# A change to a kernel

A Trainium2 kernel in raw Bass. Each change is traced through the code before it is run; then its result is given, and at the end why.

## The inputs

From the reference program:

~~~python
kernel_name = 'mk_flamingo_gated_d2_seqx_r4_7ecab4'
~~~

The reference program's inputs, by name, type and shape:

~~~text
x: float32 [16, 112, 256]
ctx_1024: float32 [16, 375, 256]
mask_BxSxS2_ff1: float32 [16, 112, 375]
mask_BxS2_bk0: bool [16, 375]
g_xattn: float32 [2]
g_ffn: float32 [2]
L0_xattn_Wq: float32 [256, 256]
L0_xattn_bq: float32 [256]
L0_xattn_Wk: float32 [256, 256]
L0_xattn_bk: float32 [256]
L0_xattn_Wv: float32 [256, 256]
L0_xattn_bv: float32 [256]
L0_ffn_Wg: float32 [8, 256]
L0_ffn_We: float32 [8, 256, 256]
L0_ffn_be: float32 [8, 256]
L1_xattn_g1: float32 [256]
L1_xattn_b1: float32 [256]
L1_xattn_g2: float32 [256]
L1_xattn_b2: float32 [256]
L1_xattn_Wq: float32 [256, 1024]
L1_xattn_Wkv: float32 [256, 2048]
L1_xattn_Wout: float32 [1024, 256]
L1_ffn_W1: float32 [8, 256, 1024]
L1_ffn_b1: float32 [8, 1024]
L1_ffn_W2: float32 [8, 512, 256]
L1_ffn_b2: float32 [8, 256]
L1_ffn_Wr: float32 [256, 8]
L1_ffn_br: float32 [8]
~~~

## The kernel

This version passes the check below. Parts that the changes do not touch are left out, as marked.

~~~python
from contextlib import ExitStack
import concourse.bass as bass
from concourse import mybir
ALU = mybir.AluOpType
ACT = mybir.ActivationFunctionType
F32 = mybir.dt.float32
F16 = mybir.dt.float16
U32 = mybir.dt.uint32
U8 = mybir.dt.uint8
I32 = mybir.dt.int32
AXIS_X = mybir.AxisListType.X
B = 16
T = 112
C = 375
D = 256
KT = D // 128
E = 8
H = 16
EPS = 1e-5
HI, LO = 0, 1
PASSES = ((HI, HI), (HI, LO), (LO, HI))
D0 = D // H
KB0, NB0 = 125, 3
SCALE0 = D0 ** -0.5
GROUPS = 4
# ... lines 26 to 36 left out
WN = W1N + W2N
# ... lines 38 to 41 left out
def need(eng, sem, per, batch, count, met=None):
    need_all(eng, met, (sem, per, batch, count))
def need_all(eng, met, *conditions):
    values = [(sem, batch * per + count) for sem, per, batch, count in conditions]
    values = [(sem, v) for sem, v in values if not isinstance(v, int) or v > 0]
    if met and any(not isinstance(v, int) for _, v in values):
        values = [(sem, v if isinstance(v, int) else eng.to_reg(v)) for sem, v in values]
        eng.wait_ge(*met)
    for sem, v in values:
        eng.wait_ge(sem, v)
# ... lines 52 to 68 left out
    return isinstance(b, int) and b == 0
def early(b, n):
    return isinstance(b, int) and b < n
# ... lines 72 to 78 stand in the diff
        bank = lambda name: ctx.enter_context(nc.psum_tensor("a_" + name, [128, 512], F32))
# ... lines 80 to 87 stand in the diff
        WE = E * D // (H // 2)
        next_f = sb("next_f", [128, next_w_dram.shape[1]], F32)
# ... lines 90 to 100 stand in the diff
        gates = sb("gates", [128, 4], F32)
        tanhs = sb("tanhs", [128, 4], F32)
        blank = sb("blank", [BLANK // 8, 8 * ROW], F32)
        x_in = sb("x_in", [T, D], F32)
        ctx_f = sb("ctx_f", [128, KT, C], F32)
        ctx_s = sb("ctx_s", [128, 2, KT, C], F16)
        keep = [sb(f"keep{i}", [T, C], F32) for i in range(2)]
        bns = sb("bns", [T, 6], F32)
        mv = sb("mv", [T, 2], F32)
        var = sb("var", [T, 1], F32)
# ... lines 111 to 121 stand in the diff
        top = sb("top", [T, RING], F32)
        sums = [sb(f"sums{i}", [T, H], F32) for i in range(2)]
        pT = sb("pT", [128, RING, 2, NB0, 128], F16)
        x_res = sb("x_res", [T, D], F32)
        o_lo = sb("o_lo", [T, H, D0], F32)
# ... lines 127 to 129 left out
        o_f = sb("o_f", [T, H, D0], F32)
        o_n = sb("o_n", [T, H, D0], F32)
# ... lines 132 to 153 left out
        x2 = sb("x2", [T, D], F32)
        ps_s = [bank(f"ps_s{i}") for i in range(2)]
# ... lines 156 to 161 left out
        s_const = sem("const")
        s_wk = sem("wk")
        s_wq = sem("wq")
        s_wv = sem("wv")
        s_wload = sem("wload")
        s_nload = sem("nload")
        s_nhi = sem("nhi")
        s_nlo = sem("nlo")
# ... lines 170 to 176 stand in the diff
        s_wehi = sem("wehi")
        s_welo = sem("welo")
# ... lines 179 to 189 left out
        s_item = sem("item")
        s_ihi = sem("ihi")
# ... lines 192 to 199 stand in the diff
        s_tr = sem("tr")
        s_phi = sem("phi")
# ... lines 202 to 206 left out
        s_on = sem("on")
# ... lines 208 to 220 left out
        s_x2 = sem("x2")
        s_store = sem("store")
# ... lines 223 to 229 stand in the diff
        PSLOT = {0: [P_K], 1: [P_K + 1], 2: [P_XT], 4: [P_Q], 5: [P_V], 6: [P_V + 1], 7: [P_V + 2]}
        DSLOT = {7: [D_XT], 8: [D_GATE], 9: [D_PAIRS[0]], 10: [D_PAIRS[1]], 11: [D_CWT], 12: [D_PAIRS[2]],
# ... lines 232 to 238 stand in the diff
        ps_i = (ps_p[0], ps_p[1], ps_p[2])
        ps_d = (ps_p[1], ps_p[2], ps_p[0])
        block = ctx.enter_context(nc.Block())
# ... lines 242 to 252 stand in the diff
            sp.dma_start(gates[:, 2:4], g_ffn.partition_broadcast(128)).then_inc(s_setup, 16)
            sp.wait_ge(s_zero, 1)
# ... lines 255 to 261 left out
            def load_mask(c, par):
                need_all(sp, settled, (s_max, H, c - 1, 0), (s_keep, 1, c, 0))
                sp.dma_start(keep[par][:, :], mask[c]).then_inc(s_mload, 16)
# ... lines 265 to 281 stand in the diff
            def clear_rows(b):
                if ahead(b, 2):
                    sp.dma_start(xs_dram[bass.ds(b * BLANK, BLANK), :].rearrange("(p j) r -> p (j r)", j=8), blank[:, :]).then_inc(s_cleared, 16)
                elif ahead(b, 1):
                    sp.dma_start(xs_dram[DUMMY:DUMMY + SLOTS, :], blank[:, 0:ROW]).then_inc(s_cleared, 16)
            def body(b, par):
                if ahead(b, 1):
# ... lines 289 to 308 stand in the diff
            sp.wait_ge(s_store, 16 * B)
            sp.wait_ge(s_cleared, 16 * (B - 1))
            sp.wait_ge(s_nlo, H)
        @block.gpsimd
        def _(pool):
# ... lines 314 to 319 left out
            def split_context(c):
                need_all(pool, settled, (s_cload, 16, c, 16), (s_item, PI, c, 0))
                pool.tensor_copy(ctx_s[:, HI, :, :], ctx_f[:, :, :]).then_inc(s_csplit, 1)
                need(pool, s_csplit, 2, c, 1)
                pool.tensor_tensor(ctx_s[:, LO, :, :], ctx_f[:, :, :], ctx_s[:, HI, :, :], ALU.subtract).then_inc(s_csplit, 1)
# ... lines 325 to 332 left out
                deviation(c, s_stats1, s_var1, s_rstd1, mv1, var1, rstd1)
            def mask_bias(c, par):
# ... lines 335 to 344 stand in the diff
                need(pool, s_rsumt, 1, c, 1)
                need(pool, s_oread, 1, c, 1)
                pool.tensor_tensor(o_n[:, :, :], o_f[:, :, :], rsum_t[:, :].unsqueeze(2).to_broadcast([T, H, D0]), ALU.mult).then_inc(s_on, 1)
# ... lines 348 to 351 left out
            def experts_low(n):
                pool.wait_ge(s_wehi, n + 1)
                cols = slice(n * WE, (n + 1) * WE)
                pool.tensor_tensor(we_s[:, LO, :, cols], we_f[:, :, cols], we_s[:, HI, :, cols], ALU.subtract).then_inc(s_welo, 1)
            def next_low(n):
                pool.wait_ge(s_nhi, n + 1)
                cols = slice(n * NEXT, (n + 1) * NEXT)
                pool.tensor_tensor(next_w[:, LO, cols], next_f[:, cols], next_w[:, HI, cols], ALU.subtract).then_inc(s_nlo, 1)
            def sum_experts(c, alone=True):
# ... lines 361 to 370 left out
                pool.tensor_tensor(x2[:, :], acc_odd[:, :], acc[:, :], ALU.add).then_inc(s_x2, 1)
            def body(b, par):
                if ahead(b, 1):
# ... lines 374 to 377 left out
                if ahead(b, 1):
                    mask_bias(b + 1, 1 - par)
                    split_queries(b + 1)
                if ahead(b, 2):
                    split_context(b + 2)
                if not first(b):
                    sum_experts(b - 1, ahead(b, 2))
                if first(b):
                    for n in range(H // 2):
                        experts_low(n)
            split_context(0)
            mask_bias(0, 0)
            deviation_x(0)
            split_queries(0)
            split_context(1)
            pool.wait_ge(s_setup, NSETUP)
            pool.tensor_copy(be_s[:, HI, :], be_f[:, :]).then_inc(s_besplit, 1)
            pool.wait_ge(s_besplit, 1)
            pool.tensor_tensor(be_s[:, LO, :], be_f[:, :], be_s[:, HI, :], ALU.subtract).then_inc(s_besplit, 1)
# ... lines 397 to 402 left out
        def _(pe):
            def product(out, sta, mov):
                for k in range(KT):
                    for n, (a, m) in enumerate(PASSES):
                        last = pe.matmul(out, sta(a, k), mov(m, k), start=(k == 0 and n == 0),
                                         stop=(k == KT - 1 and n == 2))
                return last
# ... lines 410 to 413 left out
            def item(c, par, k):
                ps = ps_i[k % 3]
                if k < 3 and isinstance(c, int) and c < 3:
                    need(pe, s_ifree, PI, c, 0)
                elif k < 3:
                    need(pe, s_dfree, DI, c - 2, k - 2)
                else:
                    need(pe, s_ifree, PI, c, k - 2)
# ... lines 422 to 425 left out
                elif P_K <= k < P_Q:
                    j = k - P_K
                    pe_wait_weights(c, 1)
                    need(pe, s_csplit, 2, c, 2)
                    last = product(ps[:, 0:C], lambda a, t: wk_s[:, a, t, j * 128:(j + 1) * 128],
                                   lambda a, t: ctx_s[:, a, t, :])
                elif k == P_Q:
# ... lines 433 to 440 stand in the diff
                    pe_wait_weights(c, 3)
                    last = product(ps[0:KB0, 0:D], lambda a, t: ctx_s[:, a, t, j * KB0:(j + 1) * KB0],
                                   lambda a, t: wv_s[:, a, t, :])
                last.then_inc(s_item, 1)
            def ditem(c, k):
# ... lines 446 to 448 left out
                elif ahead(c, 2):
                    need(pe, s_ifree, PI, c + 2, P_V + 1 + k)
# ... lines 451 to 454 left out
                elif k == D_GATE:
                    need(pe, s_dhi, 2, c, 1)
                    need(pe, s_dfree, DI, c, D_XT + 1)
                    last = product(ps[0:T, 0:E], lambda a, t: x1T[:, a, t, :], lambda a, t: wg_s[:, a, t, :])
# ... lines 459 to 461 left out
                elif k == D_BIAS:
# ... lines 463 to 466 left out
                    for n, (a, m) in enumerate(PASSES):
                        last = pe.matmul(ps[0:T, 0:D], cwT[:, a, :], be_s[:, m, :], start=(n == 0), stop=(n == 2))
                else:
                    j = D_PAIRS.index(k)
                    if first(c):
                        pe.wait_ge(s_welo, H // 2)
                    last = product(ps[0:T, :], lambda a, t: x1T[:, a, t, :],
# ... lines 474 to 488 stand in the diff
                for j in range(NB0):
                    last = pe.transpose(ps_t[h % 2][0:KB0, j * T:(j + 1) * T],
                                        prob[:, h % RING, j * KB0:(j + 1) * KB0], ident[0:T, 0:T])
                last.then_inc(s_tr, 1)
            def values(b, par, h):
                need(pe, s_phi, H, b, h + 1)
                need(pe, s_plo, H, b, h + 1)
                if h == 0:
                    need(pe, s_oread, 1, b, 0)
                    need(pe, s_ihi, 6, b, 6)
                    need(pe, s_ifree, PI, b, PI)
                for j in range(NB0):
                    for part in (HI, LO):
                        last = pe.matmul(ps_o[:, 32 * h:32 * h + 32], pT[0:KB0, h % RING, part, j, :],
                                         v_s[par][0:KB0, j, h, :, :], start=(h == 0 and j == 0 and part == HI),
                                         stop=(j == NB0 - 1 and part == LO), skip_group_check=True)
# ... lines 505 to 511 left out
            def body(b, par):
                for s in range(H):
# ... lines 514 to 521 left out
                    if ahead(b, 1):
# ... lines 523 to 528 left out
            for k in range(PI):
                if k == P_XT:
                    pe.wait_ge(s_const, 48)
# ... lines 532 to 537 left out
        def _(act):
            def item(c, par, k):
                ps = ps_i[k % 3]
# ... lines 541 to 555 stand in the diff
                    need(act, s_pv, H, c - 1, 0)
                    act.activation(v_s[par][0:KB0, j, :, HI, :],
                                   ps[0:KB0, 0:D].rearrange("p (h d) -> p h d", h=H), ACT.Copy).then_inc(s_ihi, 1)
            def ditem(c, k):
# ... lines 560 to 565 left out
                elif k in D_PAIRS:
# ... lines 567 to 571 left out
                    act.activation(scaled[j % 2][:, :], ps_d[k % 3][0:T, D:2 * D], ACT.Identity,
                                   scale=cw[:, 2 * j + 1:2 * j + 2]).then_inc(s_scaled, 1)
            def exps(b, par, h):
                need(act, s_max, H, b, h + 1)
                act.activation(prob[:, h % RING, :], prob[:, h % RING, :], ACT.Exp, bias=top[:, h % RING:h % RING + 1],
# ... lines 577 to 582 left out
            def out_lo(c):
                need(act, s_pv, H, c, H)
                act.activation(o_lo[:, :, :], ps_o[0:T, :].rearrange("p (h s d) -> p h s d", h=H, s=2)[:, :, LO, :], ACT.Copy).then_inc(s_olo, 1)
# ... lines 586 to 588 left out
            def load_next(col):
                act.wait_ge(s_welo, H // 2)
                act.dma_start(next_f[:, bass.ds(col, NLOAD)], next_w_dram[:, bass.ds(col, NLOAD)]).then_inc(s_nload, 16)
            def next_high(n):
                if n == 0:
                    act.wait_ge(s_nload, 16 * 8)
                act.activation(next_w[:, HI, n * NEXT:(n + 1) * NEXT], next_f[:, n * NEXT:(n + 1) * NEXT], ACT.Copy).then_inc(s_nhi, 1)
# ... lines 596 to 598 left out
            def body(b, par):
                for s in range(H):
                    if ahead(b, 1):
                        for k in PSLOT.get(s - 1, []):
                            if k != P_Q:
# ... lines 604 to 618 left out
                    if not ahead(b, 2) and (s >= H // 2) == ahead(b, 1):
# ... lines 620 to 625 left out
                        c, _, h = heads(s, 2, b, par)
                        phi(c, h)
                    if ahead(b, 1) and P_Q in PSLOT.get(s - 1, []):
# ... lines 629 to 639 stand in the diff
            for k in range(PI):
                item(0, 0, k)
# ... lines 642 to 651 left out
        def _(dve):
# ... lines 653 to 659 left out
            def norm_x(c):
                need(dve, s_rstd, 1, c, 1)
                need(dve, s_item, PI, c, 0)
                dve.tensor_scalar(xn[:, :], x_in[:, :], mv[:, 0:1], rstd[:, 0:1], ALU.subtract, ALU.mult).then_inc(s_xn, 1)
            def norm_x1(c):
                need(dve, s_rstd1, 1, c, 1)
                need(dve, s_ditem, DI, c, 0)
                dve.tensor_scalar(xn1[:, :], x1[:, :], mv1[:, 0:1], rstd1[:, 0:1], ALU.subtract, ALU.mult).then_inc(s_xn1, 1)
            def item(c, par, k):
# ... lines 669 to 672 left out
                if k == P_XT:
                    dve.tensor_tensor(xT[:, LO, :, :], ps[:, 0:KT * T].rearrange("p (t n) -> p t n", t=KT), xT[:, HI, :, :], ALU.subtract).then_inc(s_ifree, 1)
                elif k < P_Q:
                    j = k - P_K
                    dve.scalar_tensor_tensor(k_s[:, LO, j, :], ps[:, 0:C], bk_c[:, j:j + 1], k_s[:, HI, j, :],
                                             ALU.add, ALU.subtract).then_inc(s_ifree, 1)
                else:
                    j = k - P_V
                    dve.tensor_tensor(v_s[par][0:KB0, j, :, LO, :],
                                      ps[0:KB0, 0:D].rearrange("p (h d) -> p h d", h=H),
                                      v_s[par][0:KB0, j, :, HI, :], ALU.subtract).then_inc(s_ifree, 1)
# ... lines 684 to 687 left out
            def plo(b, h):
                need(dve, s_phi, H, b, h + 1)
                dve.tensor_tensor(pT[0:KB0, h % RING, LO, :, 0:T],
                                  ps_t[h % 2][0:KB0, 0:NB0 * T].rearrange("p (j n) -> p j n", j=NB0),
                                  pT[0:KB0, h % RING, HI, :, 0:T], ALU.subtract).then_inc(s_plo, 1)
# ... lines 693 to 705 left out
            def ditem(c, k):
                ps = ps_d[k % 3]
                if k == D_XT:
                    need(dve, s_dhi, 2, c, 1)
                    dve.tensor_tensor(x1T[:, LO, :, :], ps[:, 0:KT * T].rearrange("p (t n) -> p t n", t=KT), x1T[:, HI, :, :], ALU.subtract).then_inc(s_dfree, 1)
# ... lines 711 to 713 left out
                elif k == D_CWT:
                    need(dve, s_dhi, 2, c, 2)
                    dve.tensor_tensor(cwT[:, LO, :], ps[:, 0:T], cwT[:, HI, :], ALU.subtract).then_inc(s_dfree, 1)
# ... lines 717 to 731 left out
            def rank_experts(c):
# ... lines 733 to 738 left out
                dve.tensor_tensor(gap[:, :], best[:, 1:2], best[:, 0:1], ALU.subtract).then_inc(s_route, 1)
# ... lines 740 to 754 left out
            def body(b, par):
                for s in range(H):
# ... lines 757 to 759 left out
                    if ahead(b, 1):
# ... lines 761 to 775 left out
                    if ahead(b, 1) and s == 0:
                        moments_x(b + 1)
                    if ahead(b, 1) and s == 1:
                        norm_x(b + 1)
                    if not first(b):
                        if s == 9:
                            rank_experts(b - 1)
                        if s == 5:
# ... lines 784 to 791 stand in the diff
                dve.tensor_tensor(wqkv[:, LO, :, lo:hi], wqkv_f[:, :, lo:hi], wqkv[:, HI, :, lo:hi], ALU.subtract).then_inc(s_wlo, 1)
                if n == 0:
                    stats_x(0)
                    moments_x(0)
# ... lines 796 to 801 stand in the diff
            for k in range(PI):
                item(0, 0, k)
# ... lines 804 to 817 left out
IT = INNER // 128
NK = C + T
NKP = 488
WKV, WQ, WOUT = KT * 2 * INNER, KT * INNER, IT * D
# ... lines 822 to 826 left out
def phase_attention_large_heads(nc, ctx_tok, mask, g_xattn, g_ffn, g1, b1, g2, b2, wr, br, consts, w_s,
                                x2_dram, acc_dram, xs_dram, w_all, w_dram, b2_all, ones, cum, s_rows, head, s_head,
                                ident_h, s_ident, b1_f):
    with ExitStack() as ctx:
        sb = lambda name, shape, dt: ctx.enter_context(nc.sbuf_tensor("b_" + name, shape, dt))
        sem = lambda name: ctx.enter_context(nc.semaphore("b_" + name))
        bank = lambda name: ctx.enter_context(nc.psum_tensor("b_" + name, [128, 512], F32))
# ... lines 834 to 837 left out
        wq_s = w_s[:, :, WKV:WKV + WQ].rearrange("p s (k n) -> p s k n", k=KT)
# ... lines 839 to 859 left out
        q_s = [sb(f"q_s{i}", [128, 2, IT, T], F16) for i in range(2)]
        k_s = [sb(f"k_s{i}", [128, 2, IT, NK], F16) for i in range(2)]
# ... lines 862 to 896 left out
        both = sb("both", [T, E], F16)
        order = sb("order", [T, T], F32)
        before = sb("before", [T, T], F16)
# ... lines 900 to 907 left out
        ps_s = [bank(f"ps_s{i}") for i in range(3)]
# ... lines 909 to 929 left out
        s_ihi = sem("ihi")
        s_ifree = sem("ifree")
        s_score = sem("score")
# ... lines 933 to 957 left out
        s_row = sem("row")
# ... lines 959 to 964 left out
        ITEMS = [("k", 0), ("k", 1), ("k", 2), ("k", 3), ("q", 0), ("k", 4), ("q", 1), ("k", 5), ("k", 6), ("k", 7)]
        ITEMS += [("v", n) for n in range(2 * NB1)]
        P_V, PI = ITEMS.index(("v", 0)), len(ITEMS)
# ... lines 968 to 981 left out
        XSLOT = {1: ("h", 0), 2: ("r", 0), 3: ("q", 0), 4: ("q", 1), 6: ("h", 1), 8: ("n", 0), 9: ("h", 2), 10: ("n", 1), 11: ("n", 2),
# ... lines 983 to 995 left out
        def _(sp):
            settled = (s_zero, 8)
            def load_tokens(c):
                need(sp, s_norm, 2, c, 0, settled)
                sp.dma_start(ctx_t[:, :, :], ctx_tok[c].rearrange("(j p) d -> p j d", p=KB0)).then_inc(s_cload, 16)
                sp.dma_start(x2_t[:, :], x2_dram[c]).then_inc(s_xload, 16)
# ... lines 1002 to 1004 left out
            def residual(c):
                need(sp, s_hfree, HI_, c, 0, settled)
                sp.dma_start(x_res[:, :], x2_dram[c]).then_inc(s_rload, 16)
# ... lines 1008 to 1038 left out
        def _(pool):
            pool.memset(neg_half[:, :], -0.5).then_inc(s_zero, 1)
            pool.memset(mv[:, :, :], 0.0).then_inc(s_zero, 1)
            for i in range(2):
                pool.memset(tok_s[i][:, :, :, NK:NKP], 0.0).then_inc(s_zero, 1)
                pool.memset(keep[i][:, C:NK], 0.0).then_inc(s_zero, 1)
# ... lines 1045 to 1061 left out
            def mask_bias(c, par):
                need_all(pool, settled, (s_mload, 16, c, 16), (s_max, H, c - 1, 0))
                pool.tensor_scalar(keep[par][:, 0:C], keep_u[:, :], -1.0, MASKED, ALU.add, ALU.mult).then_inc(s_keep, 1)
            def split_tokens(c, par, k):
# ... lines 1066 to 1069 left out
                else:
                    pool.tensor_copy(tok_s[par][(slice(None), HI) + cols], tok_f[(slice(None),) + cols]).then_inc(s_tsplit, 1)
                    need(pool, s_tsplit, 6, c, 2 * k + 1)
                pool.tensor_tensor(tok_s[par][(slice(None), LO) + cols], tok_f[(slice(None),) + cols],
                                   tok_s[par][(slice(None), HI) + cols], ALU.subtract).then_inc(s_tsplit, 2 if first(c) else 1)
            def low_half(b, h):
                need(pool, s_hi, H, b, h + 1, settled)
                pool.tensor_tensor(halves[:, h % TURN, LO, 0:NK], prob[:, h % RING, 0:NK], halves[:, h % TURN, HI, 0:NK],
                                   ALU.subtract).then_inc(s_lo[1], 1)
# ... lines 1079 to 1086 left out
            def second_bias():
# ... lines 1088 to 1097 left out
                pool.tensor_tensor(b2_s[:, LO, :], b2_f[:, :], b2_s[:, HI, :], ALU.subtract).then_inc(s_b2, 1)
                pool.wait_ge(s_b2, 3)
                pool.dma_start(w_dram[:, 0:2, 2 * WN:SW], b2_s[:, :, :]).then_inc(s_bstore, 16)
            def load_chunk(par, j, pair):
                q = 2 * par + j
                pool.dma_start(wch_f[j][:, :], w_all[pair][:, q * CH:(q + 1) * CH]).then_inc(s_wchload[j], 16)
            def split_chunk(b, par, j):
# ... lines 1105 to 1108 left out
                pool.tensor_tensor(wch_s[j][:, LO, :], wch_f[j][:, :], wch_s[j][:, HI, :], ALU.subtract).then_inc(s_wch, 1)
# ... lines 1110 to 1116 left out
            def rows(c):
# ... lines 1118 to 1122 left out
                for n in range(2):
                    pair = xr[n][:, 0:D].bitcast(F16)
                    pool.tensor_tensor(pair[:, D:2 * D], xn3[:, :], pair[:, 0:D], ALU.subtract).then_inc(s_row, 1)
# ... lines 1126 to 1154 left out
            def send_rows(c):
# ... lines 1156 to 1158 left out
                for n in range(2):
                    pool.indirect_dma_start(xs_dram, bass.IndirectOffsetOnAxis(ap=slot[:, n:n + 1], axis=0), xr[n][:, :], None).then_inc(s_rows, 16)
# ... lines 1161 to 1206 left out
            pool.tensor_tensor(wr_s[:, LO, :, :], wr_f[:, :, :], wr_s[:, HI, :, :], ALU.subtract).then_inc(s_wsplit, 1)
# ... lines 1208 to 1228 left out
        def _(pe):
            def product(out, sta, mov, tiles=KT):
                for k in range(tiles):
                    for n, (a, m) in enumerate(PASSES):
                        last = pe.matmul(out, sta(a, k), mov(m, k), start=(k == 0 and n == 0),
                                         stop=(k == tiles - 1 and n == 2))
                return last
            def item(c, par, k):
                ps = product_bank(k)
                kind, n = ITEMS[k]
# ... lines 1239 to 1251 left out
                else:
                    j, half = n // 2, n % 2
                    keys = slice(j * KB1, j * KB1 + rows_of(j))
# ... lines 1255 to 1285 left out
            def lend(b, par, s):
                kind, k = XSLOT[s]
# ... lines 1288 to 1309 left out
            def scores(b, par, pair):
# ... lines 1311 to 1314 left out
                for n, (a, m) in enumerate(PASSES):
                    for half in range(2):
                        rows = slice(64 * half, 64 * half + 64)
                        last = pe.matmul(ps_s[(2 * pair + half) % 3][0:T, 0:NK], q_s[par][rows, a, pair, :], k_s[par][rows, m, pair, :],
                                         start=(n == 0), stop=(n == 2))
                last.then_inc(s_score, 1)
# ... lines 1321 to 1358 left out
            for c, items in ((0, range(4)), (1, range(4, PI))):
# ... lines 1360 to 1362 left out
                for k in items:
                    if ITEMS[k][0] == "q":
                        pe.wait_ge(s_nfree, 2 * NI)
                        pe.wait_ge(s_ifree, ITEMS.index(("q", 0)) + ITEMS[k][1])
# ... lines 1367 to 1382 left out
        def _(act):
            def item(c, par, k):
                ps = product_bank(k)
                kind, n = ITEMS[k]
                need(act, s_item, PI, c, k + 1)
                if kind == "k":
                    act.activation(k_s[par][:, HI, n, :], ps[:, 0:NK], ACT.Copy).then_inc(s_ihi, 1)
                elif kind == "q":
                    act.activation(q_s[par][:, HI, 4 * n:4 * n + 4, :], ps[:, 0:4 * T].rearrange("p (j n) -> p j n", j=4), ACT.Copy).then_inc(s_ihi, 1)
                else:
# ... lines 1393 to 1395 left out
                    act.activation(v_s[par][0:r, HI, j, half * 512:(half + 1) * 512], ps[0:r, :], ACT.Copy).then_inc(s_ihi, 1)
# ... lines 1397 to 1407 left out
            def normalise(c):
# ... lines 1409 to 1413 left out
                act.activation(x2_n[:, :], x2_t[:, :], ACT.Identity, bias=shift[0:T, NB0:NB0 + 1], scale=rstd[0:T, NB0:NB0 + 1]).then_inc(s_norm, 1)
            def nitem(c, k):
# ... lines 1416 to 1418 left out
                if k < N_L:
                    act.activation(tok_f[:, k, 0:C], ps_x[:, 0:C], ACT.Identity, bias=affine[:, 1, k:k + 1], scale=affine[:, 0, k:k + 1]).then_inc(s_nfree, 1)
# ... lines 1421 to 1431 left out
            def body(b, par):
                for s in range(H):
# ... lines 1434 to 1442 left out
                    kind, k = XSLOT.get(s - 1, ("", 0))
# ... lines 1444 to 1470 left out
            for k, cols in enumerate(TOK):
                act.wait_ge(s_nfree, k + 1)
                act.activation(tok_s[0][(slice(None), HI) + cols], tok_f[(slice(None),) + cols], ACT.Copy).then_inc(s_thi, 1)
# ... lines 1474 to 1490 left out
        def _(dve):
# ... lines 1492 to 1503 left out
            def item(c, par, k):
                ps = product_bank(k)
                kind, n = ITEMS[k]
                need(dve, s_ihi, PI, c, k + 1)
                if kind == "k":
                    dve.tensor_tensor(k_s[par][:, LO, n, :], ps[:, 0:NK], k_s[par][:, HI, n, :], ALU.subtract).then_inc(s_ifree, 1)
                elif kind == "q":
                    j = 4 * n
                    dve.tensor_tensor(q_s[par][:, LO, j:j + 4, :], ps[:, 0:4 * T].rearrange("p (j n) -> p j n", j=4), q_s[par][:, HI, j:j + 4, :], ALU.subtract).then_inc(s_ifree, 1)
                else:
# ... lines 1514 to 1516 left out
                    dve.tensor_tensor(v_s[par][0:r, LO, j, cols], ps[0:r, :], v_s[par][0:r, HI, j, cols], ALU.subtract).then_inc(s_ifree, 1)
# ... lines 1518 to 1522 left out
            def low_half(b, h):
                need(dve, s_hi, H, b, h + 1)
                dve.tensor_tensor(halves[:, h % TURN, LO, 0:NK], prob[:, h % RING, 0:NK], halves[:, h % TURN, HI, 0:NK],
                                  ALU.subtract).then_inc(s_lo[0], 1)
# ... lines 1527 to 1535 left out
            def hitem(c, k):
                if k < H_O:
                    need(dve, s_hhi, 3, c, k + 1)
                    dve.tensor_tensor(oT[:, LO, 4 * k:4 * k + 4, :], ps_x[:, 0:4 * T].rearrange("p (j n) -> p j n", j=4), oT[:, HI, 4 * k:4 * k + 4, :], ALU.subtract).then_inc(s_hfree, 1)
# ... lines 1540 to 1548 left out
                elif k == H_X:
                    need(dve, s_hhi, 3, c, 3)
                    dve.tensor_tensor(x3T[:, LO, :, :], ps_x[:, 0:KT * T].rearrange("p (t n) -> p t n", t=KT), x3T[:, HI, :, :], ALU.subtract).then_inc(s_hfree, 1)
                else:
# ... lines 1553 to 1561 left out
                    dve.tensor_tensor(gap[:, :], best[:, 1:2], best[:, 0:1], ALU.subtract).then_inc(s_route, 1)
            def norm_x3(c):
                need(dve, s_rstd3, 1, c, 1)
                need(dve, s_row, 4, c, 0)
                dve.tensor_scalar(xn3[:, :], x3[:, :], mv3[:, 0:1], rstd3[:, 0:1], ALU.subtract, ALU.mult).then_inc(s_xn3, 1)
# ... lines 1567 to 1581 left out
            def body(b, par):
                for s in range(H):
# ... lines 1584 to 1593 left out
                    kind, k = XSLOT.get(s - 1, ("", 0))
# ... lines 1595 to 1632 left out
XT, XSEM = 12, 4
STAGES, AHEAD = 4, 2
# ... lines 1635 to 1637 left out
def phase_experts(nc, w_dram, xs_dram, acc_dram, ones, cum, s_rows, head, s_head, ident, s_ident, b1_f, out):
    with ExitStack() as ctx:
        sb = lambda name, shape, dt: ctx.enter_context(nc.sbuf_tensor("c_" + name, shape, dt))
        sem = lambda name: ctx.enter_context(nc.semaphore("c_" + name))
        bank = lambda name, n=512, dt=F32: ctx.enter_context(nc.psum_tensor("c_" + name, [128, n], dt))
# ... lines 1643 to 1704 left out
        def _(sp):
            def load(i):
# ... lines 1707 to 1715 left out
                sp.dma_start(xt[i % XT][:, :], xs_dram[bass.ds(r, SLOTS), :]).then_inc(s_x[i % XSEM], 16)
# ... lines 1717 to 1742 left out
        def _(pool):
# ... lines 1744 to 1748 left out
            def low(i):
# ... lines 1750 to 1752 left out
                pool.tensor_tensor(act_s[:, i % 2, LO, :, :], act_f[:, i % 2, :, :], act_s[:, i % 2, HI, :, :], ALU.subtract).then_inc(s_alo, 1)
# ... lines 1754 to 1766 left out
        def _(pe):
            def transposes(i):
# ... lines 1769 to 1771 left out
                rows = xt[i % XT][:, 0:D].bitcast(F16)
# ... lines 1773 to 1775 left out
            def hidden(i):
                w1 = stage[i % STAGES][:, 0:2 * WN].rearrange("p (s n) -> p s n", s=2)[:, :, 0:W1N].rearrange("p s (k n) -> p s k n", k=KT)
# ... lines 1778 to 1816 left out
        def _(act):
# ... lines 1818 to 1822 left out
            def silu(i, m):
# ... lines 1824 to 1829 left out
                act.activation(sil[:, n % 2, :], ps_a[n % 2][:, 0:SLOTS], ACT.Silu, bias=b1[:, i % STAGES, m:m + 1]).then_inc(s_sil, 1)
# ... lines 1831 to 1853 left out
        def _(dve):
# ... lines 1855 to 1859 left out
            def product(i, m):
                n = i * FT + m
                dve.wait_ge(s_sil, n + 1)
                dve.wait_ge(s_g, n + 1)
                if m == 0:
                    dve.wait_ge(s_stage, i * (PIECES + 1) - PIECES + 1 if i else 1)
                if i >= 2:
                    dve.wait_ge(s_alo, i - 1)
                dve.scalar_tensor_tensor(act_f[:, i % 2, m, :], ps_g[n % 2][:, 0:SLOTS], b1[:, i % STAGES, FT + m:FT + m + 1], sil[:, n % 2, :],
                                         ALU.add, ALU.mult).then_inc(s_act, 1)
# ... lines 1870 to 1886 left out
            dve.tensor_tensor(step[:, :], count[:, 1:E + 1], count[:, 0:E], ALU.subtract).then_inc(s_valid, 1)
# ... lines 1888 to 1904 left out
            dve.tensor_tensor(local[:, :], number[:, :], begin[:, :], ALU.subtract).then_inc(s_valid, 1)
# ... lines 1906 to 1916 left out
            dve.scalar_tensor_tensor(left[:, :], gain[:, :], count[:, 0:1], passed[:, :], ALU.add, ALU.subtract).then_inc(s_valid, 1)
# ... lines 1918 to 1926 left out
            for i in range(TILES):
# ... lines 1928 to 1930 left out
                for m in range(FT):
                    product(i, m)
                    if e is not None:
                        stage_piece(i + AHEAD, m, e)
                if i + 1 < TILES:
                    aim(i + 1)
# ... lines 1937 to 1942 stand in the diff
        head = ctx.enter_context(nc.sbuf_tensor("head", [128, SW], F16))
        ones = ctx.enter_context(nc.sbuf_tensor("ones", [128, 128], F16))
# ... lines 1945 to 1948 left out
        s_head = ctx.enter_context(nc.semaphore("head_load"))
        s_rows = ctx.enter_context(nc.semaphore("rows"))
# ... lines 1951 to 1957 stand in the diff
        phase_experts(nc, w_split, xs, acc, ones, cum, s_rows, head, s_head, ident_h, s_ident, b1_f, out)
def kernel(x, ctx_1024, mask_BxSxS2_ff1, mask_BxS2_bk0, g_xattn, g_ffn,
# ... lines 1960 to 1966 left out
    rows = lambda w: w.reshape(-1, 128, w.shape[-1]).transpose(1, 0, 2)
# ... lines 1968 to 1978 left out
    arrays = {
        "x": as_np(x), "ctx": as_np(ctx_1024), "consts": consts,
        "ctxT": as_np(ctx_1024).reshape(B, C, KT, 128).transpose(0, 3, 2, 1),
# ... lines 1982 to 2005 left out
~~~

## The check

Each version is built for the chip and then run in the instruction-level simulator with its race detector on. The run must end, and the outputs must be finite and agree with the reference within bounds. A version can fail by a data race, a semaphore race, a deadlock, NaN or inf, wrong values, a read of memory that it has not written, or a refusal by the build. The simulator fills memory that was never written with NaN and refuses most reads of bytes that still belong to an earlier tile.

## Change 1, to the kernel above

~~~diff
--- before.py
+++ after.py
@@ -72,7 +72,7 @@
 def ahead(b, n):
     return not (isinstance(b, int) and b + n > B - 1)
 def phase_attention_small_heads(nc, x, ctxT, mask, g_xattn, g_ffn, wq, wk, wv, bq, bk, bv, wg, we, be, consts,
-                                x2_dram, next_w, next_w_dram, xs_dram):
+                                x2_dram, next_w, next_w_dram, xs_dram, k_dram, q_dram):
     with ExitStack() as ctx:
         sb = lambda name, shape, dt: ctx.enter_context(nc.sbuf_tensor("a_" + name, shape, dt))
         sem = lambda name: ctx.enter_context(nc.semaphore("a_" + name))
@@ -80,8 +80,8 @@
         const = sb("const", [128, NCONST], F32)
         ident = const[:, IDENT:IDENT + 128]
         neg_half = sb("neg_half", [128, 1], F32)
-        wqkv_f = sb("wqkv_f", [128, KT, 512 + 512 + E], F32)
-        wqkv = sb("wqkv", [128, 2, KT, 512 + 512 + E], F16)
+        wqkv_f = sb("wqkv_f", [128, KT, 3 * D + E], F32)
+        wqkv = sb("wqkv", [128, 2, KT, 3 * D + E], F16)
         we_s = sb("we_s", [128, 2, KT, E * D], F16)
         NEXT = next_w_dram.shape[1] // H
         NLOAD = next_w_dram.shape[1] // 8
@@ -90,11 +90,12 @@
         we_f = next_f[:, 0:KT * E * D].rearrange("p (k n) -> p k n", k=KT)
         be_f = sb("be_f", [128, D], F32)
         be_s = sb("be_s", [128, 2, D], F16)
-        wq_s = wqkv[:, :, :, 0:512].rearrange("p s k (g m) -> p s k g m", g=GROUPS)
-        wk_s = wqkv[:, :, :, 512:768]
-        wv_s = wqkv[:, :, :, 768:1024]
-        wg_s = wqkv[:, :, :, 1024:1024 + E]
-        bq_c = sb("bq_c", [128, GROUPS], F32)
+        wq_s = wqkv[:, :, :, 0:D]
+        wk_s = wqkv[:, :, :, D:2 * D]
+        wv_s = wqkv[:, :, :, 2 * D:3 * D]
+        wg_s = wqkv[:, :, :, 3 * D:3 * D + E]
+        bq_g = sb("bq_g", [128, GROUPS], F32)
+        bq_c = sb("bq_c", [128, KT], F32)
         bk_c = sb("bk_c", [128, KT], F32)
         bv_r = sb("bv_r", [128, D], F32)
         bv_t = sb("bv_t", [T, D], F32)
@@ -111,11 +112,13 @@
         rstd = sb("rstd", [T, 1], F32)
         xn = sb("xn", [T, D], F32)
         xT = sb("xT", [128, 2, KT, T], F16)
-        q_f = sb("q_f", [128, GROUPS * T], F32)
-        q_s = sb("q_s", [128, 2, GROUPS * T], F16)
-        q_masked = [sb(f"q_masked{i}", [128, 2, 4, GROUPS * T], F16) for i in range(2)]
+        q_f = sb("q_f", [128, KT, T], F32)
+        q_s = sb("q_s", [128, 2, KT, T], F16)
+        STACK = 3 * D0
+        Q_PARTS, K_PARTS = (HI, HI, LO), (HI, LO, HI)
+        q_stack = [sb(f"q_stack{i}", [128, H // 2, T], F16) for i in range(2)]
         k_s = sb("k_s", [128, 2, 2, C], F16)
-        k_stack = [sb(f"k_stack{i}", [128, GROUPS, C], F16) for i in range(2)]
+        k_stack = [sb(f"k_stack{i}", [128, H // 2, C], F16) for i in range(2)]
         v_s = [sb(f"v_s{i}", [128, NB0, H, 2, D0], F16) for i in range(2)]
         RING = 4
         prob = sb("prob", [T, RING, C], F32)
@@ -170,7 +173,6 @@
         s_bvt = sem("bvt")
         s_xb = sem("xb")
         s_zero = sem("zero")
-        s_zq = sem("zq")
         s_besplit = sem("besplit")
         s_whi = sem("whi")
         s_wlo = sem("wlo")
@@ -192,8 +194,10 @@
         s_ifree = sem("ifree")
         s_qhi = sem("qhi")
         s_qlo = sem("qlo")
-        s_qmask = sem("qmask")
+        s_qstack = sem("qstack")
         s_kstack = sem("kstack")
+        s_kout = sem("kout")
+        s_qout = sem("qout")
         s_score = sem("score")
         s_max = sem("max")
         s_exp = sem("exp")
@@ -223,7 +227,7 @@
         PI = 7
         P_K, P_XT, P_Q, P_V = 0, 2, 3, 4
         NSETUP = 16 * 4
-        QMASK = 16 * 8
+        NSTACK = 16 * 6
         DI = 8
         D_XT, D_GATE, D_CWT, D_PAIRS, D_BIAS = 0, 1, 4, (2, 3, 5, 6), 7
         ROUTE = 9
@@ -232,7 +236,7 @@
                  13: [D_PAIRS[3]], 14: [D_BIAS]}
         DREAD = {8: [D_XT], 9: [D_GATE], 11: [D_PAIRS[0]], 12: [D_PAIRS[1], D_CWT], 13: [D_PAIRS[2]],
                  14: [D_PAIRS[3]], 15: [D_BIAS]}
-        WPARTS = ((512, 768), (0, 512), (768, 1024 + E))
+        WPARTS = ((D, 2 * D), (0, D), (2 * D, 3 * D + E))
         def heads(s, lag, b, par):
             h = s - lag
             return (b, par, h) if h >= 0 else (b - 1, 1 - par, h + H)
@@ -242,11 +246,14 @@
         @block.sync
         def _(sp):
             sp.dma_start(ctx_f[:, :, :], ctxT[0]).then_inc(s_cload, 16)
-            sp.dma_start(wqkv_f[:, :, 512:768], wk).then_inc(s_wk, 16)
+            sp.dma_start(wqkv_f[:, :, D:2 * D], wk).then_inc(s_wk, 16)
             sp.dma_start(x_in[:, :], x[0]).then_inc(s_xload, 16)
-            sp.dma_start(wqkv_f[:, :, 0:512], wq).then_inc(s_wq, 16)
-            sp.dma_start(wqkv_f[:, :, 768:1024], wv).then_inc(s_wv, 16)
-            sp.dma_start(wqkv_f[:, :, 1024:1024 + E], wg).then_inc(s_wv, 16)
+            sp.dma_start(wqkv_f[:, 0, 0:D].rearrange("p (g n) -> p g n", g=GROUPS),
+                         wq[:, 0, :].rearrange("p (g n) -> p g n", g=GROUPS)[:, :, 0:64]).then_inc(s_wq, 16)
+            sp.dma_start(wqkv_f[:, 1, 0:D].rearrange("p (g n) -> p g n", g=GROUPS),
+                         wq[:, 1, :].rearrange("p (g n) -> p g n", g=GROUPS)[:, :, 0:64]).then_inc(s_wq, 16)
+            sp.dma_start(wqkv_f[:, :, 2 * D:3 * D], wv).then_inc(s_wv, 16)
+            sp.dma_start(wqkv_f[:, :, 3 * D:3 * D + E], wg).then_inc(s_wv, 16)
             sp.dma_start(keep[0][:, :], mask[0]).then_inc(s_mload, 16)
             sp.dma_start(bv_r[:, :], bv.partition_broadcast(128)).then_inc(s_setup, 16)
             sp.dma_start(gates[:, 0:2], g_xattn.partition_broadcast(128)).then_inc(s_setup, 16)
@@ -265,17 +272,26 @@
             def load_residual(c):
                 need(sp, s_xb, 1, c, 0, settled)
                 sp.dma_start(x_res[:, :], x[c]).then_inc(s_rload, 16)
+            def keys_out(c, par):
+                need_all(sp, settled, (s_ihi, 6, c, P_K + 2), (s_ifree, PI, c, P_K + 2), (s_kstack, NSTACK, c - 1, 0))
+                sp.dma_start(k_dram[par], k_s[:, :, :, :]).then_inc(s_kout, 16)
             def stack_keys(c, par):
-                need_all(sp, settled, (s_ihi, 6, c, P_K + 2), (s_ifree, PI, c, P_K + 2), (s_score, H, c - 1, 1))
+                need_all(sp, settled, (s_kout, 16, c, 16), (s_score, H, c - 1, 1))
+                rows = k_dram[par].rearrange("(r a d) s t c -> a s d r (t c)", a=2, d=D0)
                 for a in range(2):
-                    for part in (HI, LO):
-                        sp.dma_start(k_stack[par][64 * part:64 * part + 64, a::2, :],
-                                     k_s[64 * a:64 * a + 64, part, :, :]).then_inc(s_kstack, 16)
-            def mask_queries(c, par):
-                need_all(sp, settled, (s_qlo, 1, c, 1), (s_score, H, c - 1, 1))
-                for m in range(4):
-                    for row in (D0 * m, 64 + D0 * m):
-                        sp.dma_start(q_masked[par][row:row + D0, :, m, :], q_s[row:row + D0, :, :]).then_inc(s_qmask, 16)
+                    for i, part in enumerate(K_PARTS):
+                        sp.dma_start(k_stack[par][64 * a + D0 * i:64 * a + D0 * (i + 1), :, :].rearrange("d (r t) c -> d r (t c)", t=KT),
+                                     rows[a, part]).then_inc(s_kstack, 16)
+            def queries_out(c, par):
+                need_all(sp, settled, (s_qlo, 1, c, 1), (s_qstack, NSTACK, c - 1, 0))
+                sp.dma_start(q_dram[par], q_s[:, :, :, :]).then_inc(s_qout, 16)
+            def stack_queries(c, par):
+                need_all(sp, settled, (s_qout, 16, c, 16), (s_score, H, c - 1, 1))
+                rows = q_dram[par].rearrange("(r a d) s t n -> a s d r (t n)", a=2, d=D0)
+                for a in range(2):
+                    for i, part in enumerate(Q_PARTS):
+                        sp.dma_start(q_stack[par][64 * a + D0 * i:64 * a + D0 * (i + 1), :, :].rearrange("d (r t) n -> d r (t n)", t=KT),
+                                     rows[a, part]).then_inc(s_qstack, 16)
             def store(c):
                 need(sp, s_x2, 1, c, 1, settled)
                 sp.dma_start(x2_dram[c], x2[:, :]).then_inc(s_store, 16)
@@ -289,20 +305,25 @@
                     load_mask(b + 1, 1 - par)
                 if not first(b):
                     load_residual(b - 1)
+                if ahead(b, 1):
+                    keys_out(b + 1, 1 - par)
                 if ahead(b, 2):
                     load_tokens(b + 2)
                 if ahead(b, 1):
                     stack_keys(b + 1, 1 - par)
-                    mask_queries(b + 1, 1 - par)
+                    queries_out(b + 1, 1 - par)
                 clear_rows(b)
+                if ahead(b, 1):
+                    stack_queries(b + 1, 1 - par)
                 if not ahead(b, 1):
                     load_residual(b)
                 if not first(b):
                     store(b - 1)
             load_tokens(1)
+            keys_out(0, 0)
             stack_keys(0, 0)
-            sp.wait_ge(s_zq, 2)
-            mask_queries(0, 0)
+            queries_out(0, 0)
+            stack_queries(0, 0)
             sp.wait_ge(s_blank, 1)
             run_batches(sp, body)
             store(B - 1)
@@ -335,10 +356,10 @@
                 need(pool, s_mload, 16, c, 16, settled)
                 pool.tensor_scalar(keep[par][:, :], keep[par][:, :], -1.0, 10000.0 / SCALE0, ALU.add, ALU.mult).then_inc(s_keep, 1)
             def split_queries(c):
-                need_all(pool, settled, (s_ifree, PI, c, P_Q + 1), (s_qmask, QMASK, c, 0))
-                pool.tensor_copy(q_s[:, HI, :], q_f[:, :]).then_inc(s_qhi, 1)
+                need_all(pool, settled, (s_ifree, PI, c, P_Q + 1), (s_qout, 16, c, 0))
+                pool.tensor_copy(q_s[:, HI, :, :], q_f[:, :, :]).then_inc(s_qhi, 1)
                 need(pool, s_qhi, 1, c, 1)
-                pool.tensor_tensor(q_s[:, LO, :], q_f[:, :], q_s[:, HI, :], ALU.subtract).then_inc(s_qlo, 1)
+                pool.tensor_tensor(q_s[:, LO, :, :], q_f[:, :, :], q_s[:, HI, :, :], ALU.subtract).then_inc(s_qlo, 1)
             def residual(c):
                 need(pool, s_rload, 16, c, 16)
                 pool.tensor_tensor(x_b[:, :], x_res[:, :], bv_t[:, :], ALU.add).then_inc(s_xb, 1)
@@ -433,8 +454,8 @@
                     pe_wait_weights(c, 2)
                     need(pe, s_ihi, 6, c, P_XT + 1)
                     need(pe, s_ifree, PI, c, P_XT + 1)
-                    for g in range(GROUPS):
-                        last = product(ps[:, g * T:(g + 1) * T], lambda a, t: wq_s[:, a, t, g, :],
+                    for j in range(KT):
+                        last = product(ps[:, j * T:(j + 1) * T], lambda a, t: wq_s[:, a, t, j * 128:(j + 1) * 128],
                                        lambda a, t: xT[:, a, t, :])
                 else:
                     j = k - P_V
@@ -474,15 +495,14 @@
                                    lambda a, t: we_s[:, a, t, j * 512:(j + 1) * 512])
                 last.then_inc(s_ditem, 1)
             def scores(b, par, h):
-                g, m = h // 4, h % 4
                 if h == 0:
-                    need(pe, s_qmask, QMASK, b, QMASK)
-                    need(pe, s_kstack, 64, b, 64)
+                    need(pe, s_qstack, NSTACK, b, NSTACK)
+                    need(pe, s_kstack, NSTACK, b, NSTACK)
                 need(pe, s_max, H, b, h - 1)
-                for part in (HI, LO):
-                    last = pe.matmul(ps_s[h % 2][0:T, 0:C], q_masked[par][:, part, m, g * T:(g + 1) * T],
-                                     k_stack[par][:, g, :], start=(part == HI), stop=(part == LO))
-                last.then_inc(s_score, 1)
+                rows = slice(64 * (h % 2), 64 * (h % 2) + STACK)
+                pair = KT * (h % 8 // 2) + h // 8
+                pe.matmul(ps_s[h % 2][0:T, 0:C], q_stack[par][rows, pair, :], k_stack[par][rows, pair, :],
+                          start=True, stop=True).then_inc(s_score, 1)
             def transposes(b, h):
                 need(pe, s_exp, H, b, h + 1)
                 need(pe, s_plo, H, b, h - 1)
@@ -541,15 +561,15 @@
                 need(act, s_item, PI, c, k + 1)
                 if k == P_Q:
                     need(act, s_qlo, 1, c, 0)
-                    for g in range(GROUPS):
-                        last = act.activation(q_f[:, g * T:(g + 1) * T], ps[:, g * T:(g + 1) * T], ACT.Identity, bias=bq_c[:, g:g + 1])
+                    for j in range(KT):
+                        last = act.activation(q_f[:, j, :], ps[:, j * T:(j + 1) * T], ACT.Identity, bias=bq_c[:, j:j + 1])
                     last.then_inc(s_ifree, 1)
                 elif k == P_XT:
                     act.activation(xT[:, HI, :, :], ps[:, 0:KT * T].rearrange("p (t n) -> p t n", t=KT), ACT.Copy).then_inc(s_ihi, 1)
                 elif k < P_Q:
                     j = k - P_K
                     if j == 0:
-                        need(act, s_kstack, 64, c, 0)
+                        need(act, s_kout, 16, c, 0)
                     act.activation(k_s[:, HI, j, :], ps[:, 0:C], ACT.Identity, bias=bk_c[:, j:j + 1]).then_inc(s_ihi, 1)
                 else:
                     j = k - P_V
@@ -629,11 +649,11 @@
                         item(b + 1, 1 - par, P_Q)
             act.dma_start(const[:, :], consts).then_inc(s_const, 16)
             act.dma_start(bk_c[:, :], bk).then_inc(s_const, 16)
-            act.dma_start(bq_c[:, :], bq).then_inc(s_const, 16)
+            act.dma_start(bq_g[:, :], bq).then_inc(s_const, 16)
             for n, (lo, hi) in enumerate(WPARTS):
-                act.wait_ge((s_wk, s_wq, s_wv)[n], 16 if n < 2 else 32)
+                act.wait_ge((s_wk, s_wq, s_wv)[n], 32 if n else 16)
                 act.activation(wqkv[:, HI, :, lo:hi], wqkv_f[:, :, lo:hi], ACT.Copy).then_inc(s_whi, 1)
-            act.wait_ge(s_const, 48)
+            act.wait_ge(s_const, 50)
             act.wait_ge(s_setup, NSETUP)
             act.activation(tanhs[:, :], gates[:, :], ACT.Tanh).then_inc(s_tanh, 1)
             act.dma_start(we_f[:, :, :], we).then_inc(s_wload, 16)
@@ -784,8 +804,6 @@
                             stats_x1(b - 1)
                         if s == 6:
                             norm_x1(b - 1)
-            for i in range(2):
-                dve.memset(q_masked[i][:, :, :, :], 0.0).then_inc(s_zq, 1)
             dve.wait_ge(s_zero, 4)
             for n, (lo, hi) in enumerate(WPARTS):
                 dve.wait_ge(s_whi, n + 1)
@@ -796,6 +814,9 @@
                 if n == 1:
                     norm_x(0)
             dve.wait_ge(s_const, 48)
+            for e in range(2):
+                rows = slice(64 * e, 64 * e + 64)
+                dve.tensor_copy(bq_c[rows, :], bq_g[rows, e::2]).then_inc(s_const, 1)
             dve.wait_ge(s_setup, NSETUP)
             dve.wait_ge(s_tanh, 1)
             dve.tensor_scalar(bv_t[:, :], bv_r[0:T, :], tanhs[0:T, 0:1], None, ALU.mult).then_inc(s_bvt, 1)
@@ -1937,6 +1958,8 @@
 def build_program(nc, a, out):
     x2 = nc.dram_tensor("x2", (B, T, D), F32, kind="Internal").ap()
     acc = nc.dram_tensor("acc", (NTOK + SLOTS, D), F32, kind="Internal").ap()
+    keys = nc.dram_tensor("keys", (2, 128, 2, KT, C), F16, kind="Internal").ap()
+    queries = nc.dram_tensor("queries", (2, 128, 2, KT, T), F16, kind="Internal").ap()
     xs = nc.dram_tensor("xs", (DUMMY + SLOTS, ROW), F32, kind="Internal").ap()
     w_split = nc.dram_tensor("w_split", (E, 128, SW), F16, kind="Internal").ap()
     with ExitStack() as ctx:
@@ -1951,7 +1974,7 @@
         with nc.sbuf_tensor("w1_s", [128, 2, WKV + WQ + WOUT], F16) as w1_s:
             phase_attention_small_heads(nc, a["x"], a["ctxT"], a["mask0"], a["g_xattn"], a["g_ffn"], a["wq0"], a["wk0"],
                                         a["wv0"], a["bq0"], a["bk0"], a["bv0"], a["wg0"], a["we0"], a["be0"], a["consts"],
-                                        x2, w1_s, a["w1"], xs)
+                                        x2, w1_s, a["w1"], xs, keys, queries)
             phase_attention_large_heads(nc, a["ctx"], a["mask1"], a["g_xattn"], a["g_ffn"], a["g1"], a["b1"], a["g2"],
                                         a["b2"], a["wr1"], a["br1"], a["consts"], w1_s, x2, acc, xs, a["w_experts"],
                                         w_split, a["b2_experts"], ones, cum, s_rows, head, s_head, ident_h, s_ident, b1_f)
~~~

### Trace

1. The hunks in order.
- Signature gains `k_dram`, `q_dram`.
- `wqkv_f`, `wqkv` shrink from 1032 to 776 columns; the `wq_s`, `wk_s`, `wv_s`, `wg_s` views move; `bq_g` [128,4] is new, `bq_c` becomes [128,2].
- `q_f`, `q_s` become [128,..,KT,T]; `q_masked` is replaced by `q_stack` [128,8,T]; `k_stack` grows to [128,8,C].
- `s_zq` and `s_qmask` go; `s_qstack`, `s_kout`, `s_qout` come; `NSTACK` = 96; `WPARTS` changes.
- SP: two `wq` loads, then `keys_out`, `stack_keys`, `queries_out`, `stack_queries` and their places in `body` and prologue.
- Pool: `split_queries` waits on `s_qout`.
- PE: P_Q product over two tiles; `scores` is one matmul of 48 rows.
- Act: P_Q bias, P_K wait, the `bq_g` load, weight waits, `s_const` 50.
- DVE: memsets of `q_masked` go; two copies into `bq_c`.
- Two internal DRAM tensors, passed on.

2. Space. Per partition: `wqkv_f` −2048, `wqkv` −2048, `q_f` −896, `q_s` −896, `q_masked` −14336, `q_stack` +3584, `k_stack` +6000 bytes. The sum falls.

3. Does the weight load still give each query channel its column? The old `wq` had four groups of 128 columns. The old stacking put HI keys on rows 0-63 and LO keys on rows 64-127, with queries read at both `D0*m` and `64+D0*m`, so the second 64 columns of a group duplicated the first. The new load takes columns 0:64 of each group into `[128,4,64]`, so column 64g+n holds channel 64g+n. Source and destination are both [128,4,64]. Tile j then holds channels 128j to 128j+127. The layout closes.

4. Bias. `bq_c[rows, :] = bq_g[rows, e::2]`: for e=1, column j takes group 1+2j on rows 64-127, channel 64(1+2j)+p' = 128j+64+p'. That matches tile j. Each copy has one input, with input and output starting at the same partition (0 or 64); shapes are [64,2] both sides.

5. Is `bq_c` written before Act reads it? DVE waits 48 (three DMAs of 16), then adds 1 twice; Act waits 50. No DVE increment exists before 48, so the waits at 48 on PE and DVE can be met only by the DMAs, and 50 only by all five. Could this hang? Act issues all three HI splits before waiting for 50. DVE needs `s_whi` 1..3, `s_zero` 4, and for `norm_x(0)` the pool's `deviation_x(0)`. Pool reaches that before `split_queries(0)`, which is the first pool step needing Act's P_Q. No cycle. The Trainium skill's page "DMA: Bandwidth & Descriptors" advises a dedicated semaphore that is 0 at first DMA use; here compute increments come only after all the DMAs finished, so its hazard of partial counts does not arise. Whether the builder dislikes the mixture is not shown.

6. Weight waits: `32 if n else 16` gives wk 16, wq 32 (two loads), wv 32 (wv and wg). `WPARTS` = (256,512), (0,256), (512,776) covers all of 776.

7. Head mapping. DRAM row is 32r+16a+d, so tile t holds head 8t+2r+a. `stack_keys` puts it at partitions 64a+16i, pair index 2r+t. `scores` uses a = h%2, pair = 2·(h%8//2)+h//8. Head 0: rows 0-47, pair 0. Head 5: a=1, r=2, t=0, pair 4. Head 8: a=0, r=0, t=1, pair 1. Head 15: a=1, r=3, t=1, pair 7. All agree; queries use the same formula.

8. Parts: Q (HI,HI,LO) against K (HI,LO,HI) gives HI·HI, HI·LO, LO·HI. Only LO·LO is lost, as in `PASSES`. Its size is around 2^-22 of the product, too small to matter to the scores.

9. Operand legality. Matmul operands start at partition 0 or 64 with 48 rows, on both sides alike. Rows 48-63 and 112-127 of the stacks are unwritten; slices 0:48 and 64:112 never touch them, so removal of the memset is harmless. Do two row tiles write one bank? The Trainium skill's page "PSUM — Partial Sum Buffer" forbids different row tiles in one bank at once. Bank is `h % 2` and row tile is `h % 2`, so each `ps_s` bank sees one row tile only. The `s_max` wait of h-1 frees head h-2's bank.

10. DMA shapes. SBUF side: 16 partitions, 4, 2C, with the partition in dim 0 only; `(t c)` merges since t steps C. DRAM side `d r (t c)` also merges. For C=375 the run is 750 elements. `k_s` [128,2,2,C] equals `k_dram[par]` in shape, and every byte of it is written by Act (HI) and DVE (LO) before `keys_out` waits `s_ihi` 6c+2 and `s_ifree` 7c+2.

11. Round trip through DRAM. `stack_keys(c)` waits `s_kout` 16(c+1) in full. Two `keys_out` in flight? `keys_out(c+1)` follows `stack_keys(c)` on SP, whose wait needed the first to be complete. So each 16 is unambiguous.

12. Reuse of `k_dram[par]`: `keys_out(c)` waits `s_kstack` 96(c-1). Could the six DMAs of c-1 fill this count while one of c-2 is unfinished? For c=2: value 96, with stacks of 0 and 1 contributing. `stack_keys(1)` waits `s_score` 16·0+1 = 1, and head 0 of batch 0 starts only after PE saw `s_kstack` 96. So batch 0's stacks finished before any of batch 1 was issued. The same holds at c=9: stack 8 waits score 16·7+1, whose matmul waited for 96·8. The suspicion closes; queries have the same chain through `s_qstack`.

13. Reuse of `k_stack[par]` and `q_stack[par]`: the wait of `s_score` 16(c-1)+1 means all sixteen matmuls of c-2 and one of c-1 finished, since matmuls complete in order. For c=0,1 the first wait is negative or 1, and buffers are fresh.

14. Reuse of `k_s`: Act for batch c waits `s_kout` 16c before its first HI write; DVE's LO write needs `s_ihi` from that Act write, and j=1 follows on Act. Reuse of `q_s`: pool waits `s_qout` 16c before the HI copy. `q_f` is guarded by `s_qlo` c at Act. All readers of both are now the out DMAs only.

15. Deadlock in `body(b)`. `keys_out(b+1)` needs K items of b+1, issued by PE in slots around 0 and 1 of batch b; they need `ctx_s` of b+1, split in the previous body from `load_tokens(b+1)`. `load_residual(b-1)` stands ahead of it. `load_tokens(b+2)` now waits behind the K items, but nothing in those items needs it. `queries_out` needs `s_qlo` b+2; pool's `split_queries(b+1)` needs P_Q and `queries_out(b)`, already issued in the earlier SP body. `stack_queries` precedes `store(b-1)`, and its wait 16b+1 needs batch b's stacks. Last body b=15: all `ahead(b,1)` calls are off. The prologue runs out, stack, out, stack with only item 0 dependencies.

16. P_Q on PE: two groups, columns 0:112 and 112:224 of one bank, each finished before the next starts; `start` clears bits and not data, so tile 0 survives. Act reads exactly these ranges.

17. Left out: `settled` definitions, `load_tokens` conditions, `run_batches`. The verdict does not rest on them. Weighing: no fault was found. The riskiest new access is the rewrite of `k_dram[par]`, closed by `(s_kstack, NSTACK, c - 1, 0)` together with the `s_score` wait in `stack_keys`. The remaining doubt is the mixed increments on `s_const`. The forecast is a pass.

Verdict before the run: it passes the check (chance of passing: 86 in 100).

### Result

The version passed the check. It also gave the right result on a Trainium2 chip.

## Why change 1 passed

A near version failed with a data race:

~~~text
RaceCondition: Serialization hazard (Pool instruction with Q7 core 4 reading SBUF partitions 64-79 then Pool instruction with Q7 core 0 reading SBUF partitions 64-79): the earlier instruction is Pool instruction #12 and engine Pool is only synchronized with Pool instructions through #10 when the current instruction issues; two Q7 cores both reading, or both writing, the same 16 SBUF partitions at the same time can corrupt data and hang the Pool engine (seen on trn2 hardware). Make the Pool engine wait for the earlier instruction's completion before it issues the current one.
Earlier instruction:
[cut]
~~~

From that version to this one:

~~~diff
--- before.py
+++ after.py
@@ -408,8 +408,4 @@
                         experts_low(n)
             split_context(0)
-            pool.wait_ge(s_const, 48)
-            for e in range(2):
-                rows = slice(64 * e, 64 * e + 64)
-                pool.tensor_copy(bq_c[rows, :], bq_g[rows, e::2]).then_inc(s_const, 1)
             mask_bias(0, 0)
             deviation_x(0)
@@ -819,4 +815,7 @@
                     norm_x(0)
             dve.wait_ge(s_const, 48)
+            for e in range(2):
+                rows = slice(64 * e, 64 * e + 64)
+                dve.tensor_copy(bq_c[rows, :], bq_g[rows, e::2]).then_inc(s_const, 1)
             dve.wait_ge(s_setup, NSETUP)
             dve.wait_ge(s_tanh, 1)
~~~

The change's easiest break is the two bias copies. The operands of the second one (e = 1) start at partition 64: `rows = slice(64 * e, 64 * e + 64)`. In this version they run on the Vector engine, as `dve.tensor_copy(bq_c[rows, :], bq_g[rows, e::2])`, which has no Q7 cores. Act reads `bq_c` only after `act.wait_ge(s_const, 50)`: 48 from three DMAs, 2 from the copies.

The near version ran them on Pool straight after `split_context(0)`. Q7 cores count from the operand's start partition, so the e = 1 copy gives partitions 64-79 to core 0. In a start-0 instruction over 128 partitions they belong to core 4. The message names that pair of cores, with Pool synchronized only through #10 while the earlier instruction is #12. That one is likely the LO subtraction of `split_context(0)`; the message is cut. `pool.wait_ge(s_const, 48)` waits for DMAs, not for it. The deciding read-read rule comes from the message; the Trainium skill's "GPSIMD Engine Reference" supports only that Pool order does not synchronise the cores.

The DRAM round trip is kept right by full waits: `(s_kout, 16, c, 16)` before stacking, and `(s_kstack, NSTACK, c - 1, 0)` before rewriting `k_dram[par]`, with `s_score` keeping batches apart.

The trace in hindsight. The forecast was right. Steps 11 to 13 decided it, closing the reuse of `k_dram`, `q_dram` and the stacks. Steps 4 and 5 checked the bias copies' layout and count, but never weighed their engine, the point on which the near version failed.

Step 14 is false: "All readers of both are now the out DMAs only". DVE also reads `k_s[:, HI, j, :]` and Pool reads `q_s[:, HI, :, :]` in their subtractions; `s_ifree` and `s_qlo` order those before the out DMAs.

Steps 3 and 4 inferred the duplicated columns of `wq` and rows of `bq`, whose host layout is left out; the correct outputs support the inference. The pass also settles step 5's doubt about mixed increments on `s_const` for the build and the simulator, and the chip run gave the right result.

To carry over. On the Vector engine, check instead its start partitions and the count its reader waits for.
